# A change to a kernel

A Trainium2 kernel in raw Bass. Each change is traced through the code before it is run; then its result is given, and at the end why.

## The inputs

From the reference program:

~~~python
kernel_name = 'mk_adaln_ffn_d2_seqx_r4_f29fa9'
~~~

The reference program's inputs, by name, type and shape:

~~~text
x: float32 [8, 256, 1024]
condB_thresholds: float32 [8]
condB_deltas: float32 [8]
condB_zeropoints: float32 [8]
itok_B_0_2: int32 [8]
L0_ffn_router_w: float32 [4, 1024]
L0_ffn_A: float32 [4, 16, 1024]
L0_ffn_B: float32 [4, 1024, 16]
L1_cond_W: float32 [1024, 1024]
L1_cond_lora_A: float32 [5, 1024, 32]
L1_cond_lora_B_w: float32 [1024, 32]
L1_ffn_gate: float32 [8, 16]
L1_ffn_kernel: float32 [1024, 1024]
L1_ffn_bias: float32 [1024]
L1_ffn_lora_A: float32 [16, 32, 1024]
L1_ffn_lora_B: float32 [16, 1024, 32]
L1_ffn_lora_A_shared: float32 [32, 1024]
L1_ffn_lora_B_shared: float32 [1024, 32]
~~~

## The kernel

This version passes the check below. Parts that the changes do not touch are left out, as marked.

~~~python
import numpy as np
import concourse.bass as bass
from concourse import mybir
F32 = mybir.dt.float32
F32R = mybir.dt.float32r
I16 = mybir.dt.int16
I32 = mybir.dt.int32
U8 = mybir.dt.uint8
ALU = mybir.AluOpType
ACT = mybir.ActivationFunctionType
AX = mybir.AxisListType.X
P = 128
BATCH = 8
TOK = 256
TT = TOK // P
D = 1024
KT = D // P
G = 8
E, R0 = 4, 16
ER = E * R0
RT = ER + E
R = 32
NL = 16
RG = P // NL
NG = R // RG
LAB = 5
HALF = D // 2
HALVES = 2
STEPS = HALVES * KT
BG = P // R
LEVELS = 63.0
TOP_K = 2.0
ZSLOTS = 4
KPARTS = 4
WARM, WARMUPS = 256, 7
LORA0 = 4.0
LORA1 = 0.5
def build(nc, a, out_t, itok):
    arena = [(nc.sbuf_base + 31) // 32 * 32]
    def place(name, shape, dt, at=None, after=0):
        size = int(np.prod(shape[1:])) * mybir.dt.size(dt)
        size = (size + 31) // 32 * 32
        if at is None:
            at = arena[0]
            arena[0] += size
        t = nc.alloc_sbuf_tensor_at(name, shape, dt, offset=at + after)
        return t[:], at
    p_hi, _ = place("p_hi", [P, HALVES, KT, HALF], F32R)
    p_lo, p_lo_at = place("p_lo", [P, HALVES, KT, HALF], F32R)
    p_hi_at = p_lo_at - HALVES * KT * HALF * 4
    half_bytes = KT * HALF * 4
    val, val_at = place("val", [P, 4, KT, TOK], F32)
    absx, _ = place("absx", [P, KT, TOK], F32)
    level, _ = place("level", [P, 2, KT, TOK], I16)
    inside, _ = place("inside", [P, 2, KT, TOK], U8)
    xq, _ = place("xq", [P, 2, KT, TOK], F32)
    ub, ub_at = place("ub", [P, 2, KT, 2, 2, R], F32R)
    ost, ost_at = place("ost", [P, TT, D], F32)
    x_hi, x_hi_at = place("x_hi", [P, 2, KT, TOK], F32R)
    x_lo, x_lo_at = place("x_lo", [P, 2, KT, TOK], F32R)
    xs, xs_at = place("xs", [P, KT // 2, TOK], F32)
    xs_last, _ = place("xs_last", [P, KT // 2, TOK], F32, ub_at, 4 * KT * R * 4)
    tb, tb_at = place("tb", [P, 2, D], F32)
    ust0, _ = place("ust0", [P, BATCH, 2, R], F32R)
    ab, ab_at = place("ab", [3 * R, 2, D], F32R)
    ab_raw, _ = place("ab_raw", [3 * R, 2, D], F32, x_lo_at)
    ra, _ = place("ra", [P, KT, RT], F32)
    betp, betp_at = place("betp", [P, KT, 2 * ER], F32R)
    mg, _ = place("mg", [P, TT, 2 * ER], F32)
    zt, zt_at = place("zt", [P, ZSLOTS, TOK], F32)
    ident, _ = place("ident", [P, P], F32R)
    ones, _ = place("ones", [P, P], F32R)
    small, _ = place("small", [P, 3 * G + BATCH + RG], F32)
    par = small[:, 0:3 * G].rearrange("p (a g) -> p a g", a=3)
    gate_rep, gsel = small[:, 3 * G:3 * G + BATCH], small[:, 3 * G + BATCH:]
    thr, _ = place("thr", [P, G], F32)
    edge, _ = place("edge", [P, G], F32)
    inv, _ = place("inv", [P, G], F32)
    shift, _ = place("shift", [P, G], F32)
    unshift, _ = place("unshift", [P, G], F32)
    width, _ = place("width", [P, G], F32)
    before, _ = place("before", [P, TT, E, E], F32)
    lg, _ = place("lg", [P, TT, E], F32)
    beats, _ = place("beats", [P, TT, E, E], F32)
    ties, _ = place("ties", [P, TT, E, E], F32)
    rank, _ = place("rank", [P, TT, E], F32)
    best, _ = place("best", [P, TT], F32)
    gap, _ = place("gap", [P, TT, E], F32)
    expo, _ = place("expo", [P, TT, E], F32)
    gates, _ = place("gates", [P, TT, E], F32)
    total, _ = place("total", [P, TT], F32)
    itok_sb, _ = place("itok_sb", [1, BATCH], I32)
    gmix, _ = place("gmix", [P, RG, BATCH], F32)
    la, _ = place("la", [P, NG, D], F32, p_hi_at)
    lb, _ = place("lb", [P, NG, D], F32, p_lo_at)
    kst, _ = place("kst", [P, KT, HALF], F32, p_hi_at, half_bytes)
    aefft, _ = place("aefft", [P, KT, BATCH * R], F32, p_lo_at, half_bytes)
    alt, _ = place("alt", [P, BATCH // BG, D], F32, p_lo_at, half_bytes + KT * BATCH * R * 4)
    kp_hi, _ = place("kp_hi", [P, KT, HALF], F32R, x_hi_at)
    kp_lo, _ = place("kp_lo", [P, KT, HALF], F32R, x_lo_at)
    bias_raw, _ = place("bias_raw", [P, D], F32, ab_at)
    bias, _ = place("bias", [P, D], F32R, ab_at, D * 4)
    w_bytes = KT * P * 4
    w_hi = [place(f"w_hi{i}", [P, KT, P], F32R, ub_at, 2 * i * w_bytes)[0] for i in range(2)]
    w_lo = [place(f"w_lo{i}", [P, KT, P], F32R, ub_at, (2 * i + 1) * w_bytes)[0] for i in range(2)]
    wst = [place(f"wst{i}", [P, KT, P], F32, at)[0] for i, at in enumerate((xs_at, betp_at))]
    ident_raw, _ = place("ident_raw", [P, P], F32, zt_at)
    tst, _ = place("tst", [P, 2, D], F32, tb_at)
    ust1, _ = place("ust1", [P, BATCH, 2, R], F32R, zt_at, 2 * TOK * 4)
    ust = [ust0, ust1]
    warm, _ = place("warm", [P, WARM], F32, tb_at)
    bw, bw_at = place("bw", [P, KT, P], F32)
    bet_raw, _ = place("bet_raw", [P, KT, ER], F32, bw_at)
    bu, _ = place("bu", [P, 2, 2 * R], F32, bw_at, KT * ER * 4)
    bu_parts, _ = place("bu_parts", [P, 4 * R], F32, bw_at, KT * ER * 4 + 4 * R * 4)
    cbd, _ = place("cbd", [P, BATCH // BG, P], F32, zt_at, TOK * 4)
    bdmask, _ = place("bdmask", [P, P], F32, zt_at, P * 4)
    al_raw, _ = place("al_raw", [P, LAB, KT, R], F32, val_at, KT * TOK * 4 + 2 * LAB * KT * R * 4)
    al_hl, _ = place("al_hl", [P, LAB, KT, 2, R], F32R, val_at, KT * TOK * 4)
    assert arena[0] <= nc.sbuf_usable_end, (arena[0], nc.sbuf_usable_end)
    t_dram = nc.dram_tensor("t_dram", (R, BATCH, D), F32).ap()
    u_dram = nc.dram_tensor("u_dram", (BATCH, P, KT, 2, R), F32).ap()
    al_dram = nc.dram_tensor("al_dram", (LAB, P, KT, 2, R), F32).ap()
    bank = [nc.alloc_psum_tensor(f"bank{i}", [P, HALF], F32)[:] for i in range(8)]
# ... lines 125 to 127 left out
    zbank, midbank = bank[6], bank[7]
    misc, cbank = zbank, midbank
    kring = [[sbank[0], sbank[1], zbank], [zbank, midbank]]
    ubank = [sbank[i][:, 0:BATCH * R].rearrange("p (b r) -> p b r", b=BATCH) for i in range(2)]
    mgbank = midbank[:, HALF // 2:HALF]
    sem = nc.alloc_semaphore
    bdmask_in, ident_in, before_in, ab_in, bw_in, itok_in, alt_in, ra_in = (
        sem(n) for n in ("bdmask_in", "ident_in", "before_in", "ab_in", "bw_in", "itok_in", "alt_in", "ra_in"))
    lb_in = [sem(f"lb_in{g}") for g in range(NG)]
    xq_in = [sem("xq_in0"), sem("xq_in1")]
    k2_in, w_in, bet_in = sem("k2_in"), [sem("w_in0"), sem("w_in1")], sem("bet_in")
    bias_in, x_done = sem("bias_in"), sem("x_done")
    ones_made, bias_hi_made, bias_made, taken = sem("ones_made"), sem("bias_hi_made"), sem("bias_made"), sem("taken")
    lora_in = [sem(f"lora_in{g}") for g in range(NG)]
    small_in, warm_made = sem("small_in"), sem("warm_made")
    k_part_in = [sem(f"k_part_in{i}") for i in range(KPARTS)]
    ab_hi_made, ab_lo_made = sem("ab_hi_made"), sem("ab_lo_made")
    xs_in, z_read = sem("xs_in"), sem("z_read")
    u_stored = [sem("u_stored0"), sem("u_stored1")]
    ub_in = [sem("ub_in0"), sem("ub_in1")]
    tb_in = [sem("tb_in0"), sem("tb_in1")]
    t_stored = [sem(f"t_stored{g}") for g in range(NG)]
    x_first_in = sem("x_first_in")
    out_stored = [sem("out_stored0"), sem("out_stored1")]
    ident_made = sem("ident_made")
    tables, table_step, gmix_made = sem("tables"), sem("table_step"), sem("gmix_made")
    afull, afree, tfull = sem("afull"), sem("afree"), sem("tfull")
    cfull, cbd_made = sem("cfull"), sem("cbd_made")
    vfull, v_made = sem("vfull"), sem("v_made")
    t_made = sem("t_made")
    kfull, k_sum, kp_hi_made, kp_lo_made = sem("kfull"), sem("k_sum"), sem("kp_hi_made"), sem("kp_lo_made")
    w_hi_made, w_lo_made = sem("w_hi_made"), sem("w_lo_made")
    ufull, u_hi_made, u_made = sem("ufull"), sem("u_hi_made"), sem("u_made")
    al_in, al_hi_made, al_made, al_stored, xs_last_in = sem("al_in"), sem("al_hi_made"), sem("al_made"), sem("al_stored"), sem("xs_last_in")
    eye_made, z_lo_made, z_summed, bu_lo_made, bu_summed = sem("eye_made"), sem("z_lo_made"), sem("z_summed"), sem("bu_lo_made"), sem("bu_summed")
    bp_lo_made, bp_copied = sem("bp_lo_made"), sem("bp_copied")
    ofull, p_hi_made, ofree = sem("ofull"), sem("p_hi_made"), sem("ofree")
    abs_made, levels_made, raised = sem("abs_made"), sem("levels_made"), sem("raised")
    valued, masked, merged, q_made = sem("valued"), sem("masked"), sem("merged"), sem("q_made")
    act_masked, thr_made, edge_made = sem("act_masked"), sem("thr_made"), sem("edge_made")
    mid_made, gate_step, gap_made, exp_made = sem("mid_made"), sem("gate_step"), sem("gap_made"), sem("exp_made")
    gates_made = sem("gates_made")
    mg_made, mgt_full, mgt_made = sem("mg_made"), sem("mgt_full"), sem("mgt_made")
    x_hi_made, x_lo_made = sem("x_hi_made"), sem("x_lo_made")
    bet_hi_made, bet_lo_made, bpfull, bp_made = sem("bet_hi_made"), sem("bet_lo_made"), sem("bpfull"), sem("bp_made")
    mg_zeroed = sem("mg_zeroed")
    bufull, bu_made = sem("bufull"), sem("bu_made")
    zfull, zt_made = sem("zfull"), sem("zt_made")
    XPARTS = 2
    XK = KT // XPARTS
    RING = len(obank)
    CRING = len(cols)
    TILES = TT * HALVES
    AHEAD = 2
    LAGS = [(2, 3, 4, 5, 6), (3, 4, 5, 6, 7)] + [(2, 4, 5, 6, 7)] * (BATCH - 4) + [(1, 2, 3, 4, 5)] * 2
    TAKEN = [1, 1, 2, 1, 2, 2, 1, 1, 2, 1, 0, 1, 0, 1, 1, 1, 1, 1]
    ORDER = [(c, g) for c in range(BATCH) for g in range(G)]
    SLOTS = STEPS + BATCH * KT
    LAST = STEPS + BATCH * KT - 8
    rest, room = len(ORDER) - AHEAD - sum(TAKEN), LAST + 1 - len(TAKEN)
    TAKEN += [(i + 1) * rest // room - i * rest // room for i in range(room)]
    TAKEN += [0] * (SLOTS - len(TAKEN))
    starts = [AHEAD + sum(TAKEN[:i]) for i in range(SLOTS + 1)]
    GROUPS = [ORDER[starts[i]:starts[i + 1]] for i in range(SLOTS)] + [[]]
    DONE = [max([-1] + [i for i in range(SLOTS) if (c, G - 1) in GROUPS[i]]) for c in range(BATCH)]
    MID, RANK, GATE, TURN, OUT = {}, {}, {}, {}, {}
    for c, d in enumerate(DONE):
        mid_at, rank_at, gate_at, turn_at, out_at = LAGS[c]
        if c == 0:
            d = max(d, KT - mid_at)
        MID[d + mid_at], RANK[d + rank_at], GATE[d + gate_at], TURN[d + turn_at] = c, c, c, c
        OUT[d + out_at if c < ZSLOTS else max(d + out_at, STEPS + (c - ZSLOTS + 1) * KT)] = c
    OUT = {c: at for at, c in OUT.items()}
    OUT_AT = OUT
    OUT = {at: c for c, at in OUT_AT.items()}
    ACT_MASKS = (3, 6)
    def dve_masks(c, g):
        return c * (G - 1 - len(ACT_MASKS)) + g - sum(m <= g for m in ACT_MASKS)
    XAT, BUAT, ZAT = (0, 3), 2, 5
    LOADS = STEPS - 2
    def step_of(m):
        return m if m < KT else m + 2
    def load_of(n):
        return n if n < KT else 2 * KT - 1 - n if n < KT + 2 else n - 2
    def tile_of(n):
        return n if n < KT else STEPS - 1 - n
    def side(n):
        return n % 2 if n < KT else (n + 1) % 2
    def former(m):
        return {KT: KT - 1, KT + 1: KT - 2}.get(m, m - 2)
    ZEND = [max(b * KT + 1, OUT_AT[b] - STEPS) for b in range(BATCH)]
    SLACK = [3] * (BATCH - 2) + [1] * 2
    CLOSE = [z + s for z, s in zip(ZEND, SLACK)]
    ZTAKE = CLOSE
    LAG = 3
    TAKE = [max(2 * q + 1, CLOSE[q // TILES]) + LAG for q in range(BATCH * TILES)]
    def slot(b, j):
        return STEPS + b * KT + j
    def acc(c):
        return c % 2
    def turn(c, g):
        return acc(c) if g == 0 else 2 + g % 2
    x_v, w_v, k_v = a["xt"], a["w"], a["k"]
    KO = KT // KPARTS
    with nc.allow_non_contiguous_dma(reason="rows of 1 KB and small constants"), nc.Block() as block:
        @block.gpsimd
        def _(pool):
            def quant_input(c):
                if c == 1:
                    pool.wait_ge(alt_in, 16 * BATCH)
                if c >= 2:
                    pool.wait_ge(levels_made, (c - 1) * G)
                    pool.wait_ge(abs_made, c - 1)
                pool.dma_start(xq[:, c % 2], x_v[c]).then_inc(xq_in[c % 2], 16)
            pool.wait_ge(k_part_in[KPARTS - 1], 16)
            for at in (slice(0, P // 2), slice(P // 2, P)):
                pool.dma_start(al_hl[at, :, :, 0].rearrange("p l k r -> p (l k) r"),
# ... lines 245 to 248 left out
        def _(sp):
# ... lines 250 to 272 left out
            def table_rows(g):
                sp.wait_ge(t_made, HALVES * (g + 1))
                at = g // 2 * 2 * R
                sp.dma_start(t_dram[g * RG:(g + 1) * RG].rearrange("r b d -> (r b) d"), tst[at:at + 2 * R, g % 2]).then_inc(t_stored[g], 16)
# ... lines 277 to 285 left out
            def adapters(b):
                s = b % 2
                sp.dma_start(ub[:, s, :, :, 0].rearrange("p k h r -> p (k h) r").bitcast(F32), u_dram[b].rearrange("p k h r -> p (k h) r")).then_inc(ub_in[s], 16)
                sp.dma_start(ub[:, s, :, :, 1].rearrange("p k h r -> p (k h) r").bitcast(F32),
                             al_dram[bass.ds(label[b], 1)].rearrange("o p k h r -> p (o k h) r")).then_inc(ub_in[s], 16)
            def rows(b):
                sp.dma_start(tb[0:R, b % 2], t_dram[:, b]).then_inc(tb_in[b % 2], 16)
            def u_store(i):
                sp.wait_ge(u_hi_made, i + 1)
                sp.wait_ge(u_made, i + 1)
                sp.dma_start(u_dram[:, :, i].rearrange("b p h r -> p b (h r)"),
                             ust[i % 2].rearrange("p b h r -> p b (h r)").bitcast(F32)).then_inc(u_stored[i % 2], 16)
            for m in range(2, LOADS):
# ... lines 299 to 305 left out
                if m == KT + 2:
# ... lines 307 to 310 left out
                    for s in range(2):
                        rows(s)
                    sp.dma_start(bias_raw, a["bias"]).then_inc(bias_in, 16)
                    sp.wait_ge(vfull, HALVES)
                    sp.dma_start(bet_raw, a["bet"]).then_inc(bet_in, 16)
# ... lines 316 to 318 left out
            def xs_half(b, p):
                sp.wait_ge(x_lo_made, b * XPARTS + p)
                sp.dma_start(xs, x_v[b][:, p * XK:(p + 1) * XK]).then_inc(xs_in, 16)
# ... lines 322 to 329 left out
            def rows_store(b, t):
                sp.wait_ge(taken, b * TILES + (t + 1) * HALVES)
                sp.dma_start(out_t[b, t], ost[:, t]).then_inc(out_stored[t], 16)
# ... lines 333 to 336 left out
                if 0 < b < BATCH - 1:
                    sp.wait_ge(ofull, STEPS + b * TILES)
                    rows(b + 1)
                if b + 1 < BATCH:
                    xs_half(b + 1, 1)
                if b:
                    rows_store(b - 1, 1)
                if b + 2 < BATCH:
                    xs_half(b + 2, 0)
                rows_store(b, 0)
            rows_store(BATCH - 1, 1)
            for t in range(TT):
                sp.wait_ge(out_stored[t], 16 * BATCH)
        @block.scalar
        def _(act):
            def magnitude(c):
                if c:
                    act.wait_ge(q_made, c)
                nc.scalar.activation(absx, xq[:, c % 2], ACT.Abs).then_inc(abs_made, 1)
            def levels(c, g):
                if g == 0 and c == 0:
                    act.wait_ge(x_first_in, 16)
                elif g == 0:
                    act.wait_ge(xq_in[c % 2], 16 * ((c + 1) // 2))
                if c * G + g >= 2:
                    act.wait_ge(raised, c * G + g - 1)
                nc.scalar.activation(level[:, g % 2], xq[:, c % 2], ACT.Copy, scale=inv[:, g:g + 1]).then_inc(levels_made, 1)
            def raise_levels(c, g):
                act.wait_ge(levels_made, c * G + g + 1)
                if c == 0 and g == 2:
                    act.wait_ge(al_stored, 16)
                if g == 0 and c >= 2:
                    act.wait_ge(mid_made, c - 1)
                elif g >= 3:
                    act.wait_ge(merged, c * (G - 1) + g - 2)
                elif c and g:
                    act.wait_ge(merged, c * (G - 1) + 1 - g)
                nc.scalar.activation(val[:, turn(c, g)], level[:, g % 2], ACT.Relu, bias=shift[:, g:g + 1],
                                     scale=par[:, 1, g:g + 1]).then_inc(raised, 1)
            def mask(c, g):
                act.wait_ge(edge_made, 1)
                act.wait_ge(abs_made, c + 1)
                act.wait_ge(merged, c * (G - 1) + g - 2)
                nc.scalar.activation(inside[:, g % 2], absx, ACT.Sign, bias=edge[:, g - 1:g], scale=-1.0).then_inc(act_masked, 1)
            def quant(c, g):
                if g in ACT_MASKS:
                    mask(c, g)
                if g + 1 < G:
                    levels(c, g + 1)
                elif c + 1 < BATCH:
                    levels(c + 1, 0)
                raise_levels(c, g)
                if c and g == 1:
                    magnitude(c)
            def weight_hi(m):
                n = step_of(m)
                act.wait_ge(w_in[side(n)], 16 * (m // 2 + 1))
                if n >= 2:
                    act.wait_ge(ofull, n - 1)
                nc.scalar.activation(w_hi[side(n)], wst[side(n)], ACT.Copy).then_inc(w_hi_made, 1)
            def kp_split(h):
                for o in range(KT):
                    if h == 0:
                        rows_out(o)
                    act.wait_ge(k_sum, h * KT + o + 1)
                    if h == 1 and o == 0:
                        act.wait_ge(ofull, KT)
                    nc.scalar.activation(kp_hi[:, o], kst[:, o], ACT.Copy).then_inc(kp_hi_made, 1)
            def v_rows(h):
                act.wait_ge(vfull, h + 1)
                for g in range(2):
                    act.wait_ge(t_stored[g], 16)
                for s in range(2):
                    last = nc.scalar.activation(tb[R:2 * R, s, h * HALF:(h + 1) * HALF], misc[3 * R:4 * R], ACT.Copy, scale=LORA1)
                last.then_inc(v_made, 1)
            def gate_exp(c):
                act.wait_ge(gap_made, c + 1)
                nc.scalar.activation(expo, gap, ACT.Exp).then_inc(exp_made, 1)
            def gated_out(c):
                act.wait_ge(mgt_full, c + 1)
                if c >= ZSLOTS:
                    act.wait_ge(ofull, STEPS + (c - ZSLOTS + 1) * TILES)
                nc.scalar.activation(zt[2 * R:P, c % ZSLOTS], mgbank[ER:2 * ER, 0:TOK], ACT.Copy).then_inc(mgt_made, 1)
            def x_part(c, p):
                if c == 0 and p:
                    act.wait_ge(xs_last_in, 16)
                else:
                    act.wait_ge(xs_in, 16 * (c * XPARTS + p + (c == 0)))
                if c < 2:
                    act.wait_ge(ofull, STEPS)
                else:
                    act.wait_ge(x_done, c - 1)
                part = slice(p * XK, (p + 1) * XK)
                nc.scalar.activation(x_hi[:, c % 2, part], xs_last if c == 0 and p else xs, ACT.Copy).then_inc(x_hi_made, 1)
            def bu_out(c):
                act.wait_ge(bufull, c + 1)
                if c:
                    act.wait_ge(bu_made, c)
                nc.scalar.activation(bu_parts[2 * R:P], bubank[0:2 * R, 0:P], ACT.Copy).then_inc(bu_lo_made, 1)
            def z_lo_out(c):
                act.wait_ge(z_read, c + 1)
                if c >= ZSLOTS:
                    act.wait_ge(ofull, STEPS + (c - ZSLOTS + 1) * TILES)
                nc.scalar.activation(zt[0:2 * R, c % ZSLOTS], zbank[2 * R:P, 0:TOK], ACT.Copy).then_inc(z_lo_made, 1)
            def bp_lo_out():
                for h in range(HALVES):
                    act.wait_ge(bpfull, h + 1)
                    for g in range(2, NG):
                        act.wait_ge(t_stored[g], 16)
                    nc.scalar.activation(tb[2 * R:P, 0, h * HALF:(h + 1) * HALF], bpbank[h][0:ER], ACT.Copy).then_inc(bp_lo_made, 1)
            def bp_copy():
                act.wait_ge(bp_made, HALVES)
                nc.scalar.activation(tb[2 * R:P, 1], tb[2 * R:P, 0], ACT.Copy).then_inc(bp_copied, 1)
            def bias_hi():
                act.wait_ge(bias_in, 16)
                nc.scalar.activation(bias, bias_raw, ACT.Copy).then_inc(bias_hi_made, 1)
            def out_tile(n):
                c, (t, h) = n // TILES, divmod(n % TILES, HALVES)
                act.wait_ge(ofull, STEPS + n + 1)
                if c:
                    act.wait_ge(out_stored[t], 16 * c)
                nc.scalar.activation(ost[:, t, h * HALF:(h + 1) * HALF], cols[n % CRING], ACT.Copy).then_inc(taken, 1)
            def rows_out(n):
                g, h = divmod(n, HALVES)
                act.wait_ge(tfull, n + 1)
                at = g // 2 * 2 * R
                nc.scalar.activation(tst[at:at + 2 * R, g % 2, h * HALF:(h + 1) * HALF], obank[n % RING][0:2 * R],
                                     ACT.Copy).then_inc(t_made, 1)
# ... lines 465 to 481 left out
            magnitude(0)
            levels(0, 1)
            raise_levels(0, 1)
            weight_hi(1)
            levels(0, 2)
            for c, g in GROUPS[0]:
                quant(c, g)
            def p_out(n):
                act.wait_ge(ofull, n + 1)
                h, i = n // KT, tile_of(n)
                nc.scalar.activation(p_hi[:, h, i], obank[n % RING], ACT.Copy).then_inc(p_hi_made, 1)
            for n in range(STEPS):
                if n == KT:
                    kp_split(1)
                if n and n + 1 < STEPS and n + 1 not in (KT, KT + 1):
                    weight_hi(load_of(n + 1))
                if n < KT:
                    act.wait_ge(ufull, n + 1)
                    if n >= 2:
                        act.wait_ge(u_stored[n % 2], 16 * (n // 2))
                    nc.scalar.activation(ust[n % 2][:, :, 0], ubank[n % 2], ACT.Copy).then_inc(u_hi_made, 1)
                if n:
                    p_out(n - 1)
                if n == KT:
                    v_rows(1)
                if n == STEPS - 1:
                    act.wait_ge(w_lo_made, LOADS - 1)
                    act.wait_ge(bet_in, 16)
                    nc.scalar.activation(betp[:, :, ER:2 * ER], bet_raw, ACT.Copy).then_inc(bet_hi_made, 1)
                    act.wait_ge(ident_made, 1)
                    for i in range(2):
                        last = nc.scalar.activation(bu[0:2 * R, i], ident[0:2 * R, 0:2 * R].bitcast(F32), ACT.Copy)
                    last.then_inc(eye_made, 1)
                if n in OUT:
                    gated_out(OUT[n])
                if n == STEPS - 2:
                    bias_hi()
                for c, g in GROUPS[n + 1]:
                    quant(c, g)
                if n in RANK:
                    gate_exp(RANK[n])
            p_out(STEPS - 1)
            for p in range(XPARTS):
                x_part(0, p)
            for c, g in GROUPS[STEPS + 1]:
                quant(c, g)
            bu_out(0)
            bp_lo_out()
            z_lo_out(0)
            for q in range(BATCH * KT + LAG + 1):
                b, j = divmod(q, KT)
                if q in ZTAKE:
                    z = ZTAKE.index(q)
                    act.wait_ge(zfull, z + 1)
                    nc.scalar.activation(zt[0:2 * R, z % ZSLOTS], zbank[0:2 * R, 0:TOK], ACT.Copy).then_inc(zt_made, 1)
                if q == 2:
                    bp_copy()
                if 0 < b < BATCH and j == 0:
                    z_lo_out(b)
                for n in range(BATCH * TILES):
                    if TAKE[n] == q:
                        out_tile(n)
                if slot(b, j) in OUT:
                    gated_out(OUT[slot(b, j)])
                if 0 < q < BATCH * KT:
                    for c, g in GROUPS[slot(b, j) + 1]:
                        quant(c, g)
                if slot(b, j) in RANK:
                    gate_exp(RANK[slot(b, j)])
                if b + 1 < BATCH and j in XAT:
                    x_part(b + 1, XAT.index(j))
                if b + 1 < BATCH and j == BUAT + 3:
                    bu_out(b + 1)
            for n in range(BATCH * TILES):
                if TAKE[n] > BATCH * KT + LAG:
                    out_tile(n)
        @block.vector
        def _(dve):
            def value(c, g):
                dve.wait_ge(raised, c * G + g + 1)
                v = val[:, turn(c, g)]
                nc.vector.tensor_scalar(v, v, width[:, g:g + 1], unshift[:, g:g + 1], ALU.min, ALU.add).then_inc(valued, 1)
            def mask(c, g):
                if g == 1:
                    dve.wait_ge(abs_made, c + 1)
                    if c:
                        dve.wait_ge(merged, c * (G - 1))
                elif g >= 3:
                    dve.wait_ge(merged, c * (G - 1) + g - 2)
                nc.vector.tensor_scalar(inside[:, g % 2], absx, thr[:, g - 1:g], None, ALU.is_le).then_inc(masked, 1)
            def merge(c, g):
                dve.wait_ge(valued, c * G + g + 1)
                if g in ACT_MASKS:
                    dve.wait_ge(act_masked, c * len(ACT_MASKS) + ACT_MASKS.index(g) + 1)
                else:
                    dve.wait_ge(masked, dve_masks(c, g))
                if g >= 2:
                    dve.wait_ge(merged, c * (G - 1) + g - 1)
                nc.vector.copy_predicated(val[:, acc(c)], inside[:, g % 2], val[:, turn(c, g)]).then_inc(merged, 1)
            def finish(c):
                dve.wait_ge(merged, (c + 1) * (G - 1))
                nc.vector.scalar_tensor_tensor(val[:, acc(c)], absx, thr[:, G - 1:G], val[:, acc(c)],
                                               ALU.is_gt, ALU.mult).then_inc(q_made, 1)
            def quant(c, g):
                value(c, g)
                if g == 1:
                    mask(c, 1)
                if g and g + 1 < G and g + 1 not in ACT_MASKS:
                    mask(c, g + 1)
                if g:
                    merge(c, g)
                if g + 1 == G:
                    finish(c)
            def weight_lo(m):
                n = step_of(m)
                dve.wait_ge(w_hi_made, m + 1)
                if n >= 2:
                    dve.wait_ge(ofull, n - 1)
                nc.vector.tensor_tensor(w_lo[side(n)], wst[side(n)], w_hi[side(n)].bitcast(F32), ALU.subtract).then_inc(w_lo_made, 1)
            def k_add(h, o):
                if h:
                    dve.wait_ge(k2_in, 16)
                else:
                    dve.wait_ge(k_part_in[o // KO], 16)
                dve.wait_ge(kfull, h * KT + o + 1)
                nc.vector.tensor_tensor(kst[:, o], kring[h][o % len(kring[h])], kst[:, o], ALU.add).then_inc(k_sum, 1)
            def kp_lo_part(h):
                for o in range(KT):
                    dve.wait_ge(kp_hi_made, h * KT + o + 1)
                    nc.vector.tensor_tensor(kp_lo[:, o], kst[:, o], kp_hi[:, o].bitcast(F32), ALU.subtract).then_inc(kp_lo_made, 1)
            nc.vector.memset(warm, 1.0).then_inc(warm_made, 1)
            nc.vector.memset(ones.bitcast(F32), 1.0).then_inc(ones_made, 1)
            dve.wait_ge(small_in, 16)
            nc.vector.max(thr, par[:, 0]).then_inc(thr_made, 1)
            nc.vector.reciprocal(inv, par[:, 1])
            dve.wait_ge(thr_made, 1)
            nc.vector.scalar_tensor_tensor(edge, thr, 1.5 * 2.0 ** -24, thr, ALU.mult, ALU.add).then_inc(edge_made, 1)
            nc.vector.tensor_scalar(width, par[:, 1], LEVELS, None, ALU.mult)
            nc.vector.tensor_tensor(shift, par[:, 1], par[:, 2], ALU.mult).then_inc(table_step, 1)
            dve.wait_ge(table_step, 1)
            nc.vector.tensor_scalar(unshift, shift, -1.0, None, ALU.mult).then_inc(tables, 1)
            nc.vector.tensor_tensor(gmix, gate_rep.unsqueeze(1).to_broadcast([P, RG, BATCH]),
                                    gsel.unsqueeze(2).to_broadcast([P, RG, BATCH]), ALU.mult).then_inc(gmix_made, 1)
            nc.vector.memset(mg[:, :, 0:ER], 0.0).then_inc(mg_zeroed, 1)
            GATE_STEPS = 10
            def then(ins, n):
                ins.then_inc(gate_step, 1)
                dve.wait_ge(gate_step, n)
            def order(c):
                n = c * GATE_STEPS
                mid = midbank[:, 0:TT * RT].rearrange("p (t m) -> p t m", t=TT)
                dve.wait_ge(mid_made, c + 1)
                dve.wait_ge(before_in, 16)
                then(nc.vector.tensor_copy(lg, mid[:, :, ER:RT]), n + 1)
                then(nc.vector.reduce_max(best, lg, AX), n + 2)
                nc.vector.tensor_tensor(gap, lg, best.unsqueeze(2).to_broadcast([P, TT, E]), ALU.subtract).then_inc(gap_made, 1)
                mine = lg.unsqueeze(3).to_broadcast([P, TT, E, E])
                other = lg.unsqueeze(2).to_broadcast([P, TT, E, E])
                then(nc.vector.tensor_tensor(ties, other, mine, ALU.is_equal), n + 3)
                then(nc.vector.tensor_tensor(ties, ties, before, ALU.mult), n + 4)
                then(nc.vector.tensor_tensor(beats, other, mine, ALU.is_gt), n + 5)
                then(nc.vector.tensor_tensor(beats, beats, ties, ALU.add), n + 6)
                then(nc.vector.reduce_sum(rank, beats, AX), n + 7)
            def gate(c):
                n = c * GATE_STEPS
                mid = midbank[:, 0:TT * RT].rearrange("p (t m) -> p t m", t=TT)
                dve.wait_ge(exp_made, c + 1)
                then(nc.vector.scalar_tensor_tensor(gates, rank, TOP_K, expo, ALU.is_lt, ALU.mult), n + 8)
                then(nc.vector.reduce_sum(total, gates, AX), n + 9)
                then(nc.vector.reciprocal(total, total), n + 10)
                nc.vector.scalar_tensor_tensor(gates, gates, LORA0, total.unsqueeze(2).to_broadcast([P, TT, E]),
                                               ALU.mult, ALU.mult).then_inc(gates_made, 1)
                dve.wait_ge(gates_made, c + 1)
                nc.vector.tensor_tensor(mg[:, :, ER:2 * ER].rearrange("p t (e r) -> p t e r", e=E), mid[:, :, 0:ER].rearrange("p t (e r) -> p t e r", e=E),
                                        gates.unsqueeze(3).to_broadcast([P, TT, E, R0]), ALU.mult).then_inc(mg_made, 1)
            def x_part(c, p):
                dve.wait_ge(x_hi_made, c * XPARTS + p + 1)
                part = slice(p * XK, (p + 1) * XK)
                nc.vector.tensor_tensor(x_lo[:, c % 2, part], xs_last if c == 0 and p else xs, x_hi[:, c % 2, part].bitcast(F32),
                                        ALU.subtract).then_inc(x_lo_made, 1)
            def u_lo(n):
                dve.wait_ge(u_hi_made, n + 1)
                nc.vector.tensor_tensor(ust[n % 2][:, :, 1], ubank[n % 2], ust[n % 2][:, :, 0].bitcast(F32), ALU.subtract).then_inc(u_made, 1)
            def al_lo():
                dve.wait_ge(al_in, 16)
                dve.wait_ge(al_hi_made, 32)
                nc.vector.tensor_tensor(al_hl[:, :, :, 1], al_raw, al_hl[:, :, :, 0].bitcast(F32), ALU.subtract).then_inc(al_made, 1)
            def bp_add(h):
                dve.wait_ge(bp_lo_made, h + 1)
                at = slice(h * HALF, (h + 1) * HALF)
                nc.vector.tensor_tensor(tb[2 * R:P, 0, at], bpbank[h][ER:2 * ER], tb[2 * R:P, 0, at], ALU.add).then_inc(bp_made, 1)
            def z_add(c):
                dve.wait_ge(z_lo_made, c + 1)
                z = zt[0:2 * R, c % ZSLOTS]
                nc.vector.tensor_tensor(z, zbank[0:2 * R, 0:TOK], z, ALU.add).then_inc(z_summed, 1)
            def bu_add(c):
                dve.wait_ge(bu_lo_made, c + 1)
                part = bu_parts[2 * R:P]
                nc.vector.tensor_tensor(part, bubank[2 * R:P, 0:P], part, ALU.add).then_inc(bu_summed, 1)
                dve.wait_ge(bu_summed, c + 1)
                if c >= 2:
                    dve.wait_ge(zfull, c - 1)
                nc.vector.tensor_tensor(bu[2 * R:P, c % 2], part[:, 0:2 * R], part[:, 2 * R:4 * R], ALU.add).then_inc(bu_made, 1)
            dve.wait_ge(ab_hi_made, 1)
            lo_a, lo_b = slice(R, 2 * R), slice(2 * R, 3 * R)
# ... lines 687 to 690 left out
            for q in range(BATCH // BG):
                last = nc.vector.scalar_tensor_tensor(cbd[:, q], cbank[:, q * P:(q + 1) * P], LORA1, bdmask, ALU.mult, ALU.mult)
            last.then_inc(cbd_made, 1)
            for o in range(KT):
# ... lines 695 to 698 left out
            al_lo()
            mask(0, 1)
            mask(0, 2)
            value(0, 1)
            merge(0, 1)
            weight_lo(1)
            def ranks(k):
                if k in RANK:
                    order(RANK[k])
                if k in GATE:
                    gate(GATE[k])
            def p_out(n):
                dve.wait_ge(p_hi_made, n + 1)
                h, i = n // KT, tile_of(n)
                nc.vector.tensor_tensor(p_lo[:, h, i], obank[n % RING], p_hi[:, h, i].bitcast(F32), ALU.subtract).then_inc(ofree, 1)
            for n in range(STEPS):
                if 0 < n < KT:
                    k_add(1, n - 1)
                if n == KT:
                    kp_lo_part(1)
                if n and n + 1 < STEPS and n + 1 not in (KT, KT + 1):
                    weight_lo(load_of(n + 1))
                if n:
# ... lines 722 to 727 left out
                for i, (c, g) in enumerate(GROUPS[n]):
                    quant(c, g)
                    if i == 0 and n < KT:
                        u_lo(n)
                ranks(n)
# ... lines 733 to 735 left out
            dve.wait_ge(bias_hi_made, 1)
            nc.vector.tensor_tensor(bias[R:2 * R], bias_raw[R:2 * R], bias[R:2 * R].bitcast(F32),
                                    ALU.subtract).then_inc(bias_made, 1)
            for b in range(BATCH):
                for j in range(KT):
                    if b == 0 and j == 0:
                        bu_add(0)
                        for h in range(HALVES):
                            bp_add(h)
                        z_add(0)
                    if b + 1 < BATCH and j == BUAT + 4:
                        bu_add(b + 1)
                    if b and j == 0:
                        z_add(b)
                    ranks(slot(b, j))
                    for c, g in GROUPS[slot(b, j)]:
                        quant(c, g)
                    if b + 1 < BATCH and j - 1 in XAT:
                        x_part(b + 1, XAT.index(j - 1))
        @block.tensor
        def _(pe):
            mm = nc.tensor.matmul
            gm = gmix.rearrange("p r b -> p (r b)")
            def keep_warm(n):
                for _ in range(n):
                    mm(obank[3][:, 0:WARM], warm[:, 0:P], warm, start=True, stop=True)
# ... lines 762 to 764 left out
            def k_update(h, o):
                if h:
                    pe.wait_ge(v_made, 1)
                ring = len(kring[h])
                if h or o >= ring:
                    pe.wait_ge(k_sum, h * KT + max(o - ring + 1, 0))
                mm(kring[h][o % ring], ab[:, 0, o * P:(o + 1) * P], ab[:, 1, h * HALF:(h + 1) * HALF],
                   start=True, stop=True).then_inc(kfull, 1)
            def v_product(h):
                pe.wait_ge(k_sum, (h + 1) * KT)
                if h == 0:
                    pe.wait_ge(bw_in, 16)
                else:
                    pe.wait_ge(v_made, 1)
                for o in range(KT):
                    last = mm(misc, bw[:, o], kst[:, o], start=o == 0, stop=o == KT - 1)
                last.then_inc(vfull, 1)
            for g in range(NG):
                pe.wait_ge(lora_in[g], 16)
                for o in range(KT):
                    at = o % 2 * BATCH * R + g * BATCH * RG
                    last = mm(obank[o // 2][:, at:at + BATCH * RG], la[:, g, o * P:(o + 1) * P], gm, start=True, stop=True)
                    if g == NG - 1 and o % 2:
                        last.then_inc(afull, 1)
            pe.wait_ge(bw_in, 16)
# ... lines 790 to 793 left out
            def table_product(n):
                g, h = divmod(n, HALVES)
                pe.wait_ge(lb_in[g], 16)
                if n >= RING:
                    pe.wait_ge(t_made, n - RING + 1)
                mm(obank[n % RING][0:2 * R], gm, lb[:, g, h * HALF:(h + 1) * HALF], start=True, stop=True).then_inc(tfull, 1)
# ... lines 800 to 809 left out
            def mid(c):
                pe.wait_ge(q_made, c + 1)
                pe.wait_ge(ra_in, 16)
                if c:
                    pe.wait_ge(mgt_made, c)
                for t in range(TT):
                    for k in range(KT):
                        last = mm(midbank[:, t * RT:(t + 1) * RT], val[:, acc(c), k, t * P:(t + 1) * P], ra[:, k],
                                  start=k == 0, stop=k == KT - 1)
                last.then_inc(mid_made, 1)
            def gated_turn(c):
                pe.wait_ge(mg_made, c + 1)
                if c == 0:
                    pe.wait_ge(mg_zeroed, 1)
                for t in range(TT):
                    last = mm(mgbank[:, t * P:(t + 1) * P], mg[:, t], ident.bitcast(F32), start=True, stop=True)
                last.then_inc(mgt_full, 1)
            def bu_begin(c):
                t = c % 2
                pe.wait_ge(ub_in[t], 32 * (c // 2 + 1))
                if c:
                    pe.wait_ge(bu_made, c)
                packed = ub[:, t].rearrange("p k h a r -> p k (h a r)")
                for k in range(KT):
                    last = mm(bubank[:, 0:P], betp[:, k], packed[:, k], start=k == 0, stop=k == KT - 1)
                last.then_inc(bufull, 1)
            def z_begin(c):
                t = c % 2
                packed = ub[:, t].rearrange("p k h a r -> p k (h a r)")
                if c:
                    pe.wait_ge(zt_made, c)
                pe.wait_ge(x_lo_made, (c + 1) * XPARTS)
                for k in range(KT):
                    mm(zbank[:, 0:TOK], packed[:, k], x_hi[:, t, k], start=k == 0, stop=False)
                    last = mm(zbank[:, 0:TOK], packed[:, k], x_lo[:, t, k], start=False, stop=k == KT - 1)
                last.then_inc(z_read, 1)
            def z_end(c):
                pe.wait_ge(eye_made, 1)
                pe.wait_ge(z_summed, c + 1)
                pe.wait_ge(bu_made, c + 1)
                pe.wait_ge(mgt_made, c + 1)
                mm(zbank[0:2 * R, 0:TOK], bu[:, c % 2], zt[:, c % ZSLOTS], start=True, stop=True).then_inc(zfull, 1)
# ... lines 852 to 854 left out
            for n in range(STEPS):
                h, i = n // KT, tile_of(n)
                if h == 0:
                    pe.wait_ge(w_in[n % 2], 16 * (n // 2 + 1))
                    if i >= 2:
                        pe.wait_ge(u_made, i - 1)
                    else:
                        pe.wait_ge(k_sum, KT)
                    out = ubank[i % 2].rearrange("p b r -> p (b r)")
# ... lines 864 to 869 left out
                    if n == KT - 1:
                        k_update(1, n)
                    if n in MID:
                        mid(MID[n])
                pe.wait_ge(w_lo_made, load_of(n) + 1)
                if n < RING:
                    pe.wait_ge(t_made, NG * HALVES - RING + 1 + n)
                else:
                    pe.wait_ge(ofree, n - RING + 1)
                for o in range(KT):
# ... lines 880 to 882 left out
                    mm(obank[n % RING], w_hi[side(n)][:, o], kp_lo[:, o], start=False, stop=False)
                    if o == 0 and i * P // HALF == h:
                        mm(obank[n % RING][:, i * P % HALF:i * P % HALF + P], ident, ident, start=False, stop=False)
                    last = mm(obank[n % RING], w_lo[side(n)][:, o], kp_hi[:, o], start=False, stop=o == KT - 1)
# ... lines 887 to 889 left out
                if n == KT - 1:
                    v_product(1)
                if n in MID and h:
                    mid(MID[n])
                if n in TURN:
                    gated_turn(TURN[n])
            pe.wait_ge(bet_lo_made, 1)
            pe.wait_ge(k_sum, HALVES * KT)
# ... lines 898 to 906 left out
            def close(n):
                c, (t, h) = n // TILES, divmod(n % TILES, HALVES)
                mm(cols[n % CRING], zt[:, c % ZSLOTS, t * P:(t + 1) * P], tb[:, c % 2, h * HALF:(h + 1) * HALF],
                   start=False, stop=True).then_inc(ofull, 1)
            for q in range(BATCH * KT):
# ... lines 912 to 916 left out
                if part == 0:
                    if n < CRING - HALVES:
                        pe.wait_ge(ofree, STEPS)
                    elif n < CRING:
                        pe.wait_ge(bp_made, HALVES)
                    else:
                        pe.wait_ge(taken, n - CRING + 1)
                o, at = cols[n % CRING], slice(t * P, (t + 1) * P)
                if part == 0:
                    if n == 0:
                        pe.wait_ge(ones_made, 1)
                        pe.wait_ge(bias_made, 1)
                    mm(o, ones, bias[:, h * HALF:(h + 1) * HALF], start=True, stop=False)
                for k in range(part * KT // 2, (part + 1) * KT // 2):
                    mm(o, x_hi[:, s, k, at], p_hi[:, h, k], start=False, stop=False)
# ... lines 932 to 935 left out
                if q in ZEND:
                    z_end(ZEND.index(q))
                if q in CLOSE:
                    c = CLOSE.index(q)
                    pe.wait_ge(zt_made, c + 1)
                    pe.wait_ge(tb_in[c % 2], 16 * (c // 2 + 1))
# ... lines 942 to 945 left out
                    for m in range(c * TILES, min((c + 1) * TILES, (q + 1) // 2)):
                        close(m)
                elif part and q > CLOSE[b]:
                    close(n)
                if slot(b, j) in MID:
                    mid(MID[slot(b, j)])
                if slot(b, j) in TURN:
                    gated_turn(TURN[slot(b, j)])
                if b + 1 < BATCH and j == BUAT:
                    bu_begin(b + 1)
                if b + 1 < BATCH and j == ZAT:
                    z_begin(b + 1)
def kernel(**inputs):
# ... lines 959 to 963 left out
    before = np.broadcast_to((i4[None, :] < i4[:, None]).astype(np.float32), (P, TT, E, E))
    arrays = {
        "xt": c(v["x"].reshape(BATCH, TOK, KT, P).transpose(0, 3, 2, 1)),
        "small": c(np.concatenate([
            np.broadcast_to(np.concatenate([v["condB_thresholds"], v["condB_deltas"], v["condB_zeropoints"]]), (P, 3 * G)),
            np.tile(v["L1_ffn_gate"].T, (RG, 1)), (i16[:, None] // NL == np.arange(RG)[None, :]).astype(np.float32)], axis=1)),
# ... lines 970 to 973 left out
        "ab": c(np.tile(np.stack([v["L1_ffn_lora_A_shared"], v["L1_ffn_lora_B_shared"].T], 1), (3, 1, 1))),
        "la": c(v["L1_ffn_lora_A"].transpose(1, 0, 2).reshape(NG, P, D).transpose(1, 0, 2)),
        "lb": c(v["L1_ffn_lora_B"].transpose(2, 0, 1).reshape(NG, P, D).transpose(1, 0, 2)),
        "bw": c(np.tile(v["L1_cond_lora_B_w"].reshape(KT, P, R).transpose(1, 0, 2), (1, 1, BG))),
        "al": c(v["L1_cond_lora_A"].reshape(LAB, KT, P, R).transpose(2, 0, 1, 3)),
        "alt": c(v["L1_cond_lora_A"].transpose(0, 2, 1)),
        "bias": c(np.where((i16 % P == 0)[:, None] | (i16 == R)[:, None], v["L1_ffn_bias"][None, :], np.float32(0))),
        "bdmask": (i16[:, None] // R == i16[None, :] // R).astype(np.float32),
        "ident": np.eye(P, dtype=np.float32),
# ... lines 983 to 986 left out
    aps = {k: nc.dram_tensor(f"{k}_in", x.shape, mybir.dt.from_np(x.dtype), kind="ExternalInput").ap() for k, x in arrays.items()}
    out_t = nc.dram_tensor("out_t", (BATCH, TT, P, D), F32, kind="ExternalOutput").ap()
    itok = aps.pop("itok")
    build(nc, aps, out_t, itok)
    r = run_bass_kernel_spmd(nc, [{f"{k}_in": x for k, x in arrays.items()}], core_ids=[0])
    return r.results[0]["out_t"].reshape(BATCH, TOK, D)
~~~

## The check

Each version is built for the chip and then run in the instruction-level simulator with its race detector on. The run must end, and the outputs must be finite and agree with the reference within bounds. A version can fail by a data race, a semaphore race, a deadlock, NaN or inf, wrong values, a read of memory that it has not written, or a refusal by the build. The simulator fills memory that was never written with NaN and refuses most reads of bytes that still belong to an earlier tile.

## Change 1, to the kernel above

~~~diff
--- before.py
+++ after.py
@@ -200,7 +200,7 @@
     OUT = {c: at for at, c in OUT.items()}
     OUT_AT = OUT
     OUT = {at: c for c, at in OUT_AT.items()}
-    ACT_MASKS = (3, 6)
+    ACT_MASKS = (2, 4, 6)
     def dve_masks(c, g):
         return c * (G - 1 - len(ACT_MASKS)) + g - sum(m <= g for m in ACT_MASKS)
     XAT, BUAT, ZAT = (0, 3), 2, 5
~~~

### Trace

1. The single hunk changes `ACT_MASKS` from `(3, 6)` to `(2, 4, 6)`. It decides which engine writes `inside[:, g % 2]` for each g. It touches `inside`, reads of `absx`, `edge` and `thr`, the semaphores `masked` and `act_masked`, and the counts from `dve_masks` and `len(ACT_MASKS)`. No buffer or shape changes.

2. Count of DVE masks in the steady state. `dve_masks(c, g)` is now c*4 + g - #(m <= g). For c = 0 this gives g=1: 1, g=3: 2, g=5: 3, g=7: 4. In DVE `quant`, g=1 calls `mask(c, 1)`, and `g + 1 not in ACT_MASKS` calls masks 3, 5 and 7. That is four per channel, so the formula matches `quant` by itself.

3. Count of ACT masks. `mask(c, g)` runs in ACT `quant` at g = 2, 4, 6, three per channel. `merge` waits `act_masked >= c*3 + index + 1`: 1, 2, 3 for c=0, 10, 11, 12 for c=3, and 22, 23, 24 for c=7. These agree.

4. Does the ACT mask at g=2 overwrite `inside[:, 0]` while the previous channel still reads it? Its wait is `merged >= c*7 + 0`. The last reader of side 0 is merge(c-1, 6), count 7c-1, so the wait covers it for c >= 1. At g=4 the wait is 7c+2, which is exactly merge(c, 2). `absx` for channel c is written in `magnitude(c)` at g=1 and waited for by `abs_made >= c + 1`. This part closes.

5. Could the new waits lock up? ACT at (c, 2) needs merged 7c. `magnitude(c)`, issued one group earlier, already waited `q_made >= c`, which follows those merges. At g=4, `raise_levels(c, 4)` already waits for merged 7c+2. No cycle is added.

6. Prologue on DVE. The printed lines are fixed: `mask(0, 1)`, `mask(0, 2)`, `value(0, 1)`, `merge(0, 1)`. They do not consult `ACT_MASKS`. With the old tuple g=2 belonged to DVE. Now `AHEAD = 2` and `TAKEN[0] = 1` make `GROUPS[0] = [(0, 2)]`, and ACT runs `quant(0, 2)` right after `levels(0, 2)`, which now starts with ACT `mask(0, 2)`. So two engines write `inside[:, 0]` for the same group.

7. Are the two writes ordered? ACT's waits are `edge_made >= 1`, `abs_made >= 1` and `merged >= 0`. The last is met at once. `edge_made` comes from the DVE set-up, far ahead of the prologue masks. The printed ACT calls just before are `magnitude(0)`, `levels(0, 1)`, `raise_levels(0, 1)`, `weight_hi(1)` and `levels(0, 2)`. They wait on an input DMA and on ACT's own `levels_made` and `raised`; none waits on `masked` or on a later DVE event. The `al_stored` wait sits in `raise_levels(0, 2)`, after the mask. In the other direction, DVE `mask(0, 2)` has g=2, so neither branch waits, and `mask(0, 1)` before it waits only for `abs_made >= 1`. DVE first waits on `act_masked` in merge(0, 2), later. ACT lines 465 to 481 are left out, but they stand ahead of ACT's `magnitude(0)`, on which the DVE masks depend through `abs_made`, so a wait there cannot cover DVE `mask(0, 2)`. The Trainium skill's architecture overview says engines run in parallel and synchronise only through semaphores. The two writes to `inside[:, 0]` are unordered.

8. Second effect of the same line: the prologue adds an extra `masked` increment. Before channel 1, masks (0,1), (0,2), (0,3), (0,5), (0,7) give 5. merge(1, 1) waits `dve_masks(1, 1) = 4 + 1 = 5`, met before mask(1, 1) completes. In `quant(1, 1)` the order is value, mask(1, 1), merge(1, 1), since mask(1, 2) is no longer in between. The `valued` wait is for the instruction ahead of the mask. So merge reads `inside[:, 1]` straight after mask writes it, with no effective wait. The skill's Vector engine page states that the pipeline drain does not make a same-engine read after write safe. This is a second race, repeated for c = 2 to 7.

9. merge(0, 3): masked >= 2 is met early, yet the wait for value(0, 3), issued after mask(0, 3) on the in-order engine, covers that one. Only g=1 of later channels is exposed.

10. Weighing: nothing blocks, no operand becomes illegal, and the duplicated mask would mostly hold the same predicate, so wrong values would come later if at all. The unordered double write of `inside[:, 0]` in the prologue is met first, on every schedule in terms of ordering; the merge(1, 1) read follows. The forecast is that the race detector reports a data race.

Verdict before the run: it fails with a data race (chance of passing: 3 in 100).

### Result

The version failed with a data race.

~~~text
RaceCondition: Single-core race (core 0)
WRITE(inside_54) without proper synchronization with prior op WRITE(inside_54) which is Activation instruction #37, but this WRITE is only synchronized with Activation instructions through #32.
Prior Instruction I-589 : ACT Activation wait:S[merged]>=0 out=[dt.uint8@inside_54_set:[[4096, 128], [1, 2048]]] in=[dt.float32@absx_52_set:[[2048, 128], [1, 2048]], dt.float32@edge_74_set+1:[[8, 128], [1, 1]], -1, 0] func=ActivationFunctionType.Sign  update:S[act_masked]++1
Current Instruction I-1446 : DVE TensorScalarPtr out=[dt.uint8@inside_54_set:[[4096, 128], [1, 2048]]] in=[dt.float32@absx_52_set:[[2048, 128], [1, 2048]], dt.float32@thr_73_set+1:[[8, 128], [1, 1]]] op0=AluOpType.is_le reverse0=False op1=AluOpType.bypass reverse1=False apply_transpose=False is_tensor_scalar_addr=False is_scalar_tensor_tensor=False is_tensor_tensor_scan=False negate_second_output=False  update:S[masked]++1
~~~

## Trying a fix

Steps 6 and 7 found it: merged>=0, edge_74_set+1 and act_masked identify ACT mask(0, 2); thr_73_set+1 and masked identify the fixed DVE prologue mask(0, 2). Activation #37 lies beyond synchronized #32. Removing that prologue call leaves one writer and removes step 8's extra count.

~~~diff
--- before.py
+++ after.py
@@ -699,5 +699,4 @@
             al_lo()
             mask(0, 1)
-            mask(0, 2)
             value(0, 1)
             merge(0, 1)
~~~

ACT alone now writes the group 2 mask, and merge(0, 2) waits act_masked >= 1. DVE makes four masks per channel, so merge(1, 1) waits for the fifth, mask(1, 1) itself; later channels align likewise. ACT issues mask(0, 2) before raise_levels(0, 2), so the new dependence closes no printed cycle. The remaining risk is a left-out use of these counts, or the edge predicate at its new groups; both look small. Chance of passing: 93 in 100.

The patched version passed the check.

The run confirms that, with the prologue `mask(0, 2)` gone, the check finds no race, deadlock or wrong value; the patched version was not run on a chip. The patch cures the fault and adds no wait. It keeps all of `ACT_MASKS = (2, 4, 6)`; only the early DVE mask of group 2 goes. Exempting group 2 of channel 0 in ACT `quant` would also leave one writer, but would need the `act_masked` and `masked` counts changed too.

## Why change 1 failed

Two engines that write the same bytes need a semaphore wait between the writes. The rule is in the message; the architecture page also says that engines synchronise only through semaphores.

With `(3, 6)`, group 2 belonged to DVE alone, so in channel 0 the prologue was its only writer.

Harm on a chip from this pair is unclear: both masks hold nearly the same predicate, and `merge(0, 2)` follows both writes (not run).

The trace in hindsight. The forecast was right. Steps 6 and 7 decided it: the fixed prologue call beside `GROUPS[0] = [(0, 2)]`, and the absence of any wait between the two writers.

Step 8's second fault follows from the code: five `masked` increments stand before channel 1, and `merge(1, 1)` waits for 5, with its mask directly ahead of it. The first run stopped before showing it, and no run showed it alone. In the patched version four increments stand before channel 1, so the same wait covers `mask(1, 1)`.

The result agrees with step 7 on the left-out ACT lines: nothing there orders the pair.

To carry over. When a constant moves work between engines, look for prologue calls that hard-code the old assignment. Each one can give a buffer a second writer and add a surplus increment that lets later counted waits pass early.
